# A change to a kernel

A Trainium2 kernel in raw Bass. Each change is traced through the code before it is run; then its result is given, and at the end why.

## The inputs

The reference program's inputs, by name, type and shape:

~~~text
x: float32 [8, 256, 256]
ctx_1024: float32 [8, 256, 256]
g_xattn: float32 [1]
g_ffn: float32 [1]
L0_xattn_Wq: float32 [256, 256]
L0_xattn_Wk: float32 [256, 256]
L0_xattn_Wv: float32 [256, 256]
L0_ffn_Wg: float32 [8, 256]
L0_ffn_W1: float32 [8, 512, 256]
L0_ffn_b1: float32 [8, 512]
L0_ffn_A1: float32 [8, 16, 256]
L0_ffn_B1: float32 [8, 512, 16]
L0_ffn_W2: float32 [8, 256, 512]
L0_ffn_b2: float32 [8, 256]
L0_ffn_A2: float32 [8, 16, 512]
L0_ffn_B2: float32 [8, 256, 16]
L0_ffn_W3: float32 [8, 512, 256]
L0_ffn_b3: float32 [8, 512]
L0_ffn_A3: float32 [8, 16, 256]
L0_ffn_B3: float32 [8, 512, 16]
~~~

## The kernel

This version passes the check below. Parts that the changes do not touch are left out, as marked.

~~~python
from contextlib import ExitStack
import numpy as np
import concourse.bass as bass
from concourse import mybir
F32 = mybir.dt.float32
F32R = mybir.dt.float32r
BF16 = mybir.dt.bfloat16
I32 = mybir.dt.int32
U32 = mybir.dt.uint32
ALU = mybir.AluOpType
ACT = mybir.ActivationFunctionType
AX = mybir.AxisListType.X
P = 128
B, S, D = 8, 256, 256
E, HID, R, K = 8, 512, 16, 2
TOK = B * S
NJ = TOK // P
CH = D // P
HC = HID // P
TPB = S // P
NT_SLOTS = TOK * K // P + E - 1
XBUF = 4
KJ = K * NJ
EPS = 1e-5
GAMMA = 0.96875
KINDS = 3
WCOL = CH * HID
# ... lines 28 to 34 stand in the diff
C_TILE = C_HI + KJ
C_E = C_TILE + NT_SLOTS
C_P = C_E + E
C_PAD = C_P + 1
C_END = C_PAD + 1
# ... lines 40 to 45 stand in the diff
        def sb(stack, name, shape, dt=F32):
            return stack.enter_context(nc.sbuf_tensor(name, shape, dt))
        def sem(name):
            return whole.enter_context(nc.semaphore(name))
        bank = [whole.enter_context(nc.psum_tensor(f"bank{i}", [P, 512], F32)) for i in range(8)]
        WH = sb(whole, "WH", [P, E * KINDS * WCOL], F32R)
        WL = sb(whole, "WL", [P, E * KINDS * WCOL], BF16)
        ident = sb(whole, "ident", [P, P])
        cst = sb(whole, "cst", [P, C_END])
        tg = sb(whole, "tg", [P, 2])
        M2 = sb(whole, "M2", [P, NJ, K])
# ... lines 57 to 67 stand in the diff
        xn = sb(early, "xn", [P, TPB, D])
        xnT = sb(early, "xnT", [P, CH, S])
        xn2 = [sb(early, f"xn2_{p}", [P, TPB, D]) for p in range(2)]
        xn2T = sb(early, "xn2T", [P, CH, S])
        qT = sb(early, "qT", [P, 2, S])
        kT = sb(early, "kT", [P, 2, S])
        v = [sb(early, f"v{p}", [P, TPB, D]) for p in range(2)]
# ... lines 75 to 101 stand in the diff
        CNT = sb(route, "CNT", [P, E, NJ]); INC = sb(route, "INC", [P, E, NJ])
        ti = sb(route, "ti", [P, E], I32); ts = sb(route, "ts", [P, E], I32)
        nt = sb(route, "nt", [P, E]); tend = sb(route, "tend", [P, E]); base = sb(route, "base", [P, E])
        one8 = sb(route, "one8", [P, E])
        Z = sb(route, "Z", [P, E, NJ]); PO = sb(route, "PO", [P, E, NJ])
        PK = sb(route, "PK", [P, K, E, NJ]); pos = sb(route, "pos", [P, K, NJ])
        posi = sb(route, "posi", [P, KJ], I32); sli = sb(route, "sli", [P, KJ], I32)
        tli = sb(route, "tli", [P, KJ], I32)
        slf = sb(route, "slf", [P, KJ]); tlf = sb(route, "tlf", [P, KJ])
# ... lines 111 to 122 left out
        xh = [sb(tiles, f"xh{p}", [P, D], F32R) for p in range(2)]
        xl = [sb(tiles, f"xl{p}", [P, D], F32R) for p in range(2)]
        xb = [sb(tiles, f"xb{p}", [P, D], BF16) for p in range(2)]
        sl = sb(tiles, "sl", [P, HID]); g = sb(tiles, "g", [P, HID])
        gh = sb(tiles, "gh", [P, HID], F32R); gl = sb(tiles, "gl", [P, HID], F32R)
        gb = sb(tiles, "gb", [P, HID], BF16)
        ys = [sb(tiles, f"ys{p}", [P, D]) for p in range(2)]
        yk = [[sb(tiles, f"yk{p}{k}", [P, TPB, D]) for k in range(K)] for p in range(2)]
        tiles.close()
# ... lines 132 to 148 stand in the diff
        s_top, s_two = sem("s_top"), sem("s_two")
        s_r = sem("s_r")
        s_braw, s_bzero, s_b = sem("s_braw"), sem("s_bzero"), sem("s_b")
        s_H, s_rank, s_at, s_slots = sem("s_H"), sem("s_rank"), sem("s_at"), sem("s_slots")
        s_routed, s_e2, s_dl = sem("s_routed"), sem("s_e2"), sem("s_dl")
        s_X2 = sem("s_X2")
        s_gi, s_si = sem("s_gi"), sem("s_si")
        s_xg = [sem(f"s_xg{q}") for q in range(XBUF)]
        s_xT, s_xh, s_xl, s_xb = sem("s_xT"), sem("s_xh"), sem("s_xl"), sem("s_xb")
        s_h1, s_h3, s_silu, s_g = sem("s_h1"), sem("s_h3"), sem("s_silu"), sem("s_g")
        s_gT, s_gh, s_gl, s_gb = sem("s_gT"), sem("s_gh"), sem("s_gl"), sem("s_gb")
        s_y, s_ys = sem("s_y"), sem("s_ys")
        s_scat = [sem(f"s_scat{p}") for p in range(2)]
        s_yk = [sem(f"s_yk{p}") for p in range(2)]
# ... lines 163 to 169 stand in the diff
            with engine.Fori(1, B // 2) as r:
                for u in range(2):
                    step(2 * r + u, u, True, True, True)
            step(B, 0, False, True, True)
            step(B + 1, 1, False, False, True)
        def tile_steps(engine, step):
            turns = (NT_SLOTS - XBUF - (XBUF - 1)) // XBUF
            for i in range(XBUF):
                step(i, i, i == 0, True)
            with engine.Fori(1, turns + 1) as r:
                for q in range(XBUF):
                    step(XBUF * r + q, q, False, True)
            for i in range(XBUF * (turns + 1), NT_SLOTS):
                step(i, i % XBUF, False, i + 1 < NT_SLOTS)
        def half(s, u):
            return (s - u) // 2
        def pos_wait(eng, sm, val):
            if not isinstance(val, int) or val > 0:
# ... lines 188 to 234 stand in the diff
            for slot in range(3):
                sp.dma_start(braw[32 * slot:32 * slot + E, :], biases).then_inc(s_braw, 16)
            sp.dma_start(X2[:], x2_d.rearrange("(j p) d -> p j d", p=P)).then_inc(s_X2, 16)
            sp.wait_ge(s_scat[0], 16 * ((NT_SLOTS + 1) // 2))
            sp.wait_ge(s_scat[1], 16 * (NT_SLOTS // 2))
            def load(b, p):
                for k in range(K):
                    sp.dma_start(yk[p][k][:], y_d[bass.ds(k * TOK + b * S, S), :].rearrange("(t p) d -> p t d", p=P)
                                 ).then_inc(s_yk[p], 16)
            def store(b):
                sp.wait_ge(s_fin, b + 1)
                settle(sp)
                sp.dma_start(out[b].rearrange("(t p) d -> p t d", p=P), X2[:, bass.ds(b * TPB, TPB), :]).then_inc(s_outd, 16)
            load(0, 0)
            load(1, 1)
            with sp.Fori(0, B // 2 - 1) as r:
                for p in range(2):
                    store(2 * r + p)
                    load(2 * r + p + 2, p)
            store(B - 2)
            store(B - 1)
            sp.wait_ge(s_outd, 16 * B)
# ... lines 257 to 274 stand in the diff
                for t in range(TPB):
                    for c in range(CH):
                        last = nc.tensor.transpose(pT[:, c * S + t * P:c * S + (t + 1) * P], src[:, t, c * P:(c + 1) * P],
# ... lines 278 to 283 stand in the diff
                    for m in range(2):
                        for c in range(CH):
# ... lines 286 to 291 stand in the diff
                    for kb in range(TPB):
                        o, n = kb * S, S - kb * P
                        for m in range(2):
                            last = nc.tensor.matmul(pS[:, o:o + n], kT[:, m, kb * P:(kb + 1) * P], qT[:, m, kb * P:S],
# ... lines 296 to 309 stand in the diff
                    pe.wait_ge(s_v, s)
                    pos_wait(pe, s_x2, s - 1)
                    nc.tensor.matmul(pO[:, 0:D], ret[:, 0:P], vv[:, 0, :], start=True, stop=True)
                    nc.tensor.matmul(pO[:, D:2 * D], ret[:, P:2 * P], vv[:, 0, :], start=True, stop=False)
# ... lines 314 to 334 stand in the diff
                        pe.wait_ge(s_L, s - 2)
                    for t in range(TPB):
                        for c in range(CH):
                            last = nc.tensor.matmul(pL[:, t * E:(t + 1) * E], xn2T[:, c, t * P:(t + 1) * P], wg[:, c, :],
# ... lines 339 to 345 stand in the diff
            nc.tensor.matmul(pK[:, 0:P], tri[:], Hf, start=True, stop=True)
            nc.tensor.matmul(pQ[:, 0:P], ones[:], Hf, start=True, stop=True).then_inc(s_rank, 1)
            for kj in range(KJ):
                if kj % (KJ // 4) == 0:
                    pe.wait_ge(s_at, kj // (KJ // 4) + 1)
                last = nc.tensor.matmul(pV[:, 0:3 * NT_SLOTS], BS[:, kj, :], AT[:, kj].rearrange("p a i -> p (a i)"),
# ... lines 352 to 363 left out
            def up(dst, i, p, e, kind, sig):
                if kind == 0:
                    pos_wait(pe, s_silu, i)
# ... lines 367 to 375 left out
                last.then_inc(sig, 1)
# ... lines 377 to 381 left out
            def down(i, e):
                pos_wait(pe, s_ys, i)
# ... lines 384 to 394 left out
            def tile(i, q, first, more):
# ... lines 396 to 403 left out
                if not first:
                    down(i - 1, expert(i - 1))
            pe.wait_ge(s_routed, 1)
            pe.wait_ge(s_b, 1)
            x_transposes(0, 0)
            tile_steps(pe, tile)
            g_transposes(NT_SLOTS - 1)
# ... lines 411 to 453 stand in the diff
            pX, pH1, pG = bank[0], bank[1], bank[3]
            def x_parts(i, p):
                act.wait_ge(s_xT, i + 1)
                pos_wait(act, s_h3, i - 1)
                nc.scalar.activation(xh[p][:], pX[:, 0:D], ACT.Copy).then_inc(s_xh, 1)
                nc.scalar.activation(xb[p][:], pX[:, 0:D], ACT.Copy).then_inc(s_xb, 1)
            def g_parts(i):
                act.wait_ge(s_gT, i + 1)
                pos_wait(act, s_y, i)
                nc.scalar.activation(gh[:], pG[:, :], ACT.Copy).then_inc(s_gh, 1)
                act.wait_ge(s_gh, i + 1)
                nc.scalar.activation(gb[:], gh[:].bitcast(F32), ACT.Copy).then_inc(s_gb, 1)
            def tile(i, q, first, more):
# ... lines 467 to 469 left out
                if not first:
                    g_parts(i - 1)
                act.wait_ge(s_h1, i + 1)
                pos_wait(act, s_g, i)
                nc.scalar.activation(sl[:], pH1[:, :], ACT.Silu).then_inc(s_silu, 1)
            act.wait_ge(s_routed, 1)
            x_parts(0, 0)
            tile_steps(act, tile)
# ... lines 478 to 521 stand in the diff
            for slot in range(3):
                part = SEL[32 * slot:32 * slot + E, :, :]
                nc.gpsimd.affine_select(out=part, in_=part, compare_op=ALU.not_equal, fill=1.0, base=0,
                                        pattern=[[-1, E], [0, P]], channel_multiplier=1).then_inc(s_bzero, 1)
            pool.wait_ge(s_bzero, 5)
            pool.wait_ge(s_braw, 48)
            nc.gpsimd.tensor_copy(bhi[:], braw[:]).then_inc(s_bzero, 1)
            nc.gpsimd.tensor_copy(B3[:], braw[:]).then_inc(s_bzero, 1)
            pool.wait_ge(s_bzero, 7)
            nc.gpsimd.tensor_tensor(braw[:], braw[:], bhi[:], ALU.subtract).then_inc(s_bzero, 1)
            pool.wait_ge(s_bzero, 8)
            nc.gpsimd.tensor_copy(bmid[:], braw[:]).then_inc(s_bzero, 1)
            pool.wait_ge(s_bzero, 9)
            nc.gpsimd.tensor_copy(B3[32:64, :], braw[32:64, :]).then_inc(s_bzero, 1)
            pool.wait_ge(s_bzero, 10)
            nc.gpsimd.tensor_tensor(B3[64:96, :], braw[64:96, :], bmid[64:96, :], ALU.subtract).then_inc(s_b, 1)
            pool.wait_ge(s_b, 1)
            def gather(i, q):
                pos_wait(pool, s_xT, i - XBUF + 1)
# ... lines 541 to 543 left out
                nc.gpsimd.tensor_copy(gi[p][:], gidx[:, bass.ds(i, 1)]).then_inc(s_gi, 1)
# ... lines 545 to 549 left out
            def scatter(i, p):
                if not isinstance(i, int) or i >= 2:
                    pool.wait_ge(s_scat[p], 16 * half(i, p))
                nc.gpsimd.tensor_copy(si[p][:], sidx[:, bass.ds(i, 1)]).then_inc(s_si, 1)
# ... lines 554 to 562 left out
            def tile(i, q, first, more):
                if not isinstance(i, int) or i + XBUF - 1 < NT_SLOTS:
                    gather(i + (XBUF - 1), (q + XBUF - 1) % XBUF)
                if not first:
                    scatter(i - 1, (q + 1) % 2)
            tile_steps(pool, tile)
# ... lines 569 to 582 stand in the diff
                    last = nc.vector.tensor_tensor(dst[:], bankt[:, :].rearrange("p (m t) -> p m t", m=2), t, ALU.mult)
                last.then_inc(sig, 1)
            def stats(src, st, mv, sig, n):
                for t in range(TPB):
                    last = nc.vector.bn_stats(st[:, t, :], src[:, t, :])
                last.then_inc(s_ln, 1)
                dve.wait_ge(s_ln, n + 1)
                settle(dve)
# ... lines 591 to 646 stand in the diff
                    nc.vector.tensor_copy(L8[:], pL[:, 0:TPB * E].rearrange("p (t e) -> p t e", t=TPB)).then_inc(s_L, 1)
                    dve.wait_ge(s_L, b + 1)
                    settle(dve)
                    for t in range(TPB):
# ... lines 651 to 653 left out
                    settle(dve)
                    for t in range(TPB):
                        last = nc.vector.max_index(I8[:, t, :], M8[:, t, :], L8[:, t, :])
                    last.then_inc(s_top, 1)
                    dve.wait_ge(s_top, 2 * b + 2)
# ... lines 659 to 665 stand in the diff
                done[0] += 1
                ins.then_inc(s_r, 1)
                dve.wait_ge(s_r, done[0])
# ... lines 669 to 675 stand in the diff
            nc.vector.memset(one8[:], 1.0)
            then(nc.vector.tensor_copy(idxf[:], I2[:].rearrange("p j k -> p k j")))
            for k in range(K):
                last = nc.vector.tensor_tensor(OH[:, k], col(C_E, E).unsqueeze(2).to_broadcast([P, E, NJ]),
                                               idxf[:, k].unsqueeze(1).to_broadcast([P, E, NJ]), ALU.is_equal)
            then(last)
            nc.vector.tensor_tensor(H[:], OH[:, 0], OH[:, 1], ALU.add).then_inc(s_H, 1)
# ... lines 683 to 731 left out
            nc.vector.scalar_tensor_tensor(sidx[:], nh[:], col(C_PAD, 1), val[:], ALU.mult, ALU.add).then_inc(s_routed, 1)
            pX, pH3, pG, pY = bank[0], bank[2], bank[3], bank[4]
            def x_rest(i, p):
                dve.wait_ge(s_xh, i + 1)
                dve.wait_ge(s_xb, i + 1)
                nc.vector.tensor_tensor(xl[p][:], pX[:, 0:D], xh[p][:].bitcast(F32), ALU.subtract).then_inc(s_xl, 1)
            def g_rest(i):
                dve.wait_ge(s_gh, i + 1)
                nc.vector.tensor_tensor(gl[:], pG[:, :], gh[:].bitcast(F32), ALU.subtract).then_inc(s_gl, 1)
            def product(i):
                dve.wait_ge(s_silu, i + 1)
                dve.wait_ge(s_h3, i + 1)
                nc.vector.tensor_tensor(g[:], pH3[:, :], sl[:], ALU.mult).then_inc(s_g, 1)
            def result(i, p):
                dve.wait_ge(s_y, i + 1)
                if not isinstance(i, int) or i >= 2:
                    dve.wait_ge(s_scat[p], 16 * half(i, p))
                nc.vector.tensor_copy(ys[p][:], pY[:, 0:D]).then_inc(s_ys, 1)
# ... lines 750 to 775 left out
def shape_tables():
    f = np.float32
    base = (np.arange(0, D, 2, dtype=f) + f(0.4 * D)) / f(1.4 * D)
    at = np.arange(S, dtype=f)
    scale = np.power(base[None, :], (at[:, None] / f(512.0))).astype(f)
    freqs = (f(1.0) / np.power(f(10000.0), np.arange(D // 2, dtype=f) / f(D // 2))).astype(f)
    angle = (at[:, None] * freqs[None, :]).astype(f)
    sin, cos = np.sin(angle).astype(f), np.cos(angle).astype(f)
    inv = f(1.0) / scale
    tabs = np.stack([cos * scale, sin * scale, cos * inv, sin * inv], 0)
# ... lines 786 to 792 stand in the diff
    c[:, C_TRI:C_TRI + P] = p[:, None] < p[None, :]
    c[:, C_IOTA:C_IOTA + P] = p[None, :]
    c[:, C_SEG:C_SEG + P] = (p % NJ != 0)[None, :]
    c[:, C_HI:C_HI + KJ] = np.arange(KJ)[None, :]
    c[:, C_TILE:C_TILE + NT_SLOTS] = np.arange(NT_SLOTS)[None, :]
    c[:, C_E:C_E + E] = np.arange(E)[None, :]
# ... lines 799 to 801 left out
def kernel(**inputs):
    import concourse.bacc as bacc
    from concourse.bass_utils import run_bass_kernel_spmd
    a = {k: np.asarray(v) for k, v in inputs.items()}
    order = np.concatenate([np.arange(0, D, 2), np.arange(1, D, 2)])
    chunks = lambda w: w.reshape(-1, P, w.shape[-1]).transpose(1, 0, 2).reshape(P, -1)
    qkv = np.stack([chunks(a["L0_xattn_Wq"].T[:, order]), chunks(a["L0_xattn_Wk"].T[:, order]),
                    chunks(a["L0_xattn_Wv"].T)], 1)
# ... lines 810 to 817 stand in the diff
        "ctxT": a["ctx_1024"].transpose(0, 2, 1).reshape(B, CH, P, S).transpose(0, 2, 1, 3),
        "wqkv": qkv.reshape(P, 3, CH, D),
        "tables": tabs,
        "mask": mask,
        "gates_in": np.broadcast_to(np.concatenate([a["g_xattn"], a["g_ffn"]])[None, :], (P, 2)),
        "w_all": w_all,
        "lora": lora,
        "biases": np.concatenate([f("b1"), f("b3"), f("b2")], 1),
# ... lines 826 to 836 left out
~~~

## The check

Each version is built for the chip and then run in the instruction-level simulator with its race detector on. The run must end, and the outputs must be finite and agree with the reference within bounds. A version can fail by a data race, a semaphore race, a deadlock, NaN or inf, wrong values, a read of memory that it has not written, or a refusal by the build. The simulator fills memory that was never written with NaN and refuses most reads of bytes that still belong to an earlier tile.

## Change 1, to the kernel above

~~~diff
--- before.py
+++ after.py
@@ -28,7 +28,9 @@
 UNITS = 2 * KINDS
 UC = WCOL // 2
 LCOL = D + HID
-LROWS = 3 * 32
+LROWS = 3 * R
+NSTAGE = 4
+BROWS = 3 * 32
 BCOL = 2 * HID + D
 C_TRI, C_IOTA, C_SEG = 0, P, 2 * P
 C_HI = 3 * P
@@ -40,6 +42,7 @@
 def flamingo(nc, x, ctxT, wqkv, tables, mask, gates_in, w_all, lora, biases, wgT, ident_in, consts, out):
     xn2_d = nc.dram_tensor("xn2_rows", (TOK, D), F32, kind="Internal").ap()
     x2_d = nc.dram_tensor("x2_rows", (TOK, D), F32, kind="Internal").ap()
+    lora_d = nc.dram_tensor("lora_parts", (3, E * R, KINDS * LCOL), F32, kind="Internal").ap()
     y_d = nc.dram_tensor("y_rows", (K * TOK, D), F32, kind="Internal").ap()
     whole = ExitStack()
     with whole:
@@ -57,11 +60,10 @@
         I2 = sb(whole, "I2", [P, NJ, K])
         early = ExitStack()
         tab = sb(early, "tab", [P, 4, S])
-        msk = sb(early, "msk", [P, 3 * P])
+        msk = sb(early, "msk", [P, 2 * P])
         wq = sb(early, "wq", [P, 3, CH, D])
         wg = sb(early, "wg", [P, CH, E])
         gin = sb(early, "gin", [P, 2])
-        eps_t = sb(early, "eps_t", [P, 1])
         xs = [sb(early, f"xs{p}", [P, TPB, D]) for p in range(2)]
         x2 = [sb(early, f"x2_{p}", [P, TPB, D]) for p in range(2)]
         cx = [sb(early, f"cx{p}", [P, CH, S]) for p in range(2)]
@@ -75,27 +77,28 @@
         ret = sb(early, "ret", [P, 3 * P])
         tA = sb(early, "tA", [P, 2, S])
         tB = sb(early, "tB", [P, 2, S])
-        stage = [sb(early, f"stage{i}", [P, UC]) for i in range(3)]
-        LR = sb(early, "LR", [LROWS, LCOL])
-        LS = sb(early, "LS", [LROWS, LCOL], F32R)
+        stage = [sb(early, f"stage{i}", [P, UC]) for i in range(NSTAGE)]
+        LS = [sb(early, f"LS{i}", [LROWS, LCOL], F32R) for i in range(2)]
         st1 = sb(early, "st1", [P, TPB, 6]); mv1 = sb(early, "mv1", [P, TPB, 2])
-        sd1 = sb(early, "sd1", [P, TPB]); rs1 = sb(early, "rs1", [P, TPB])
+        eps_t = sb(early, "eps_t", [P, 1])
+        sd1 = sb(early, "sd1", [P, TPB]); sd2 = sb(early, "sd2", [P, TPB])
+        rs1 = sb(early, "rs1", [P, TPB]); nm1 = sb(early, "nm1", [P, TPB])
         st2 = sb(early, "st2", [P, TPB, 6]); mv2 = sb(early, "mv2", [P, TPB, 2])
-        sd2 = sb(early, "sd2", [P, TPB]); rs2 = sb(early, "rs2", [P, TPB])
+        rs2 = sb(early, "rs2", [P, TPB]); nm2 = sb(early, "nm2", [P, TPB])
         L8 = sb(early, "L8", [P, TPB, E])
         M8 = sb(early, "M8", [P, TPB, 8])
         I8 = sb(early, "I8", [P, TPB, 8], U32)
         early.close()
-        SEL = sb(whole, "SEL", [LROWS, E, P], BF16)
-        B3 = sb(whole, "B3", [LROWS, BCOL], BF16)
+        SEL = sb(whole, "SEL", [BROWS, E, P], BF16)
+        B3 = sb(whole, "B3", [BROWS, BCOL], BF16)
         X2 = sb(whole, "X2", [P, NJ, D])
         gate = sb(whole, "gate", [P, K, NJ])
         gidx = sb(whole, "gidx", [P, NT_SLOTS], U32)
         sidx = sb(whole, "sidx", [P, NT_SLOTS], U32)
         eid = sb(whole, "eid", [1, NT_SLOTS], I32)
         route = ExitStack()
-        braw = sb(route, "braw", [LROWS, BCOL]); bmid = sb(route, "bmid", [LROWS, BCOL], BF16)
-        bhi = sb(route, "bhi", [LROWS, BCOL], BF16)
+        braw = sb(route, "braw", [BROWS, BCOL]); bmid = sb(route, "bmid", [BROWS, BCOL], BF16)
+        bhi = sb(route, "bhi", [BROWS, BCOL], BF16)
         tri = sb(route, "tri", [P, P], BF16); ones = sb(route, "ones", [P, P], BF16)
         idxf = sb(route, "idxf", [P, K, NJ])
         OH = sb(route, "OH", [P, K, E, NJ], BF16); H = sb(route, "H", [P, E, NJ], BF16)
@@ -132,17 +135,17 @@
         s_waited = sem("s_waited")
         s_tab, s_gin, s_cst = sem("s_tab"), sem("s_gin"), sem("s_cst")
         s_xload, s_ctx = [sem(f"s_xload{p}") for p in range(2)], [sem(f"s_ctx{p}") for p in range(2)]
-        s_stage = [sem(f"s_stage{i}") for i in range(3)]
-        s_lraw, s_lzero = sem("s_lraw"), sem("s_lzero")
-        s_store = sem("s_store")
+        s_stage = [sem(f"s_stage{i}") for i in range(NSTAGE)]
+        s_lraw, s_lhi, s_lpart, s_lstore = sem("s_lraw"), sem("s_lhi"), sem("s_lpart"), sem("s_lstore")
+        s_ls = [sem(f"s_ls{i}") for i in range(2)]
+        s_store = [sem(f"s_store{p}") for p in range(2)]
         s_eps, s_tg = sem("s_eps"), sem("s_tg")
-        s_lhi, s_lfix = sem("s_lhi"), sem("s_lfix")
         s_unit, s_add, s_wh, s_wl = sem("s_unit"), sem("s_add"), sem("s_wh"), sem("s_wl")
         s_kproj, s_vproj, s_qproj = sem("s_kproj"), sem("s_vproj"), sem("s_qproj")
         s_krot, s_qrot, s_kT, s_qT, s_v = sem("s_krot"), sem("s_qrot"), sem("s_kT"), sem("s_qT"), sem("s_v")
         s_scores, s_ret, s_out, s_x2 = sem("s_scores"), sem("s_ret"), sem("s_out"), sem("s_x2")
-        s_mv1, s_sd1, s_xn, s_xnTp, s_xnT = sem("s_mv1"), sem("s_sd1"), sem("s_xn"), sem("s_xnTp"), sem("s_xnT")
-        s_mv2, s_sd2, s_xn2, s_xn2Tp, s_xn2T = (sem("s_mv2"), sem("s_sd2"), sem("s_xn2"), sem("s_xn2Tp"),
+        s_mv1, s_sd1, s_nm1, s_xn, s_xnTp, s_xnT = sem("s_mv1"), sem("s_sd1"), sem("s_nm1"), sem("s_xn"), sem("s_xnTp"), sem("s_xnT")
+        s_mv2, s_sd2, s_nm2, s_xn2, s_xn2Tp, s_xn2T = (sem("s_mv2"), sem("s_sd2"), sem("s_nm2"), sem("s_xn2"), sem("s_xn2Tp"),
                                                  sem("s_xn2T"))
         s_logit, s_L = sem("s_logit"), sem("s_L")
         s_ln = sem("s_ln")
@@ -163,7 +166,9 @@
         s_sum, s_fin = sem("s_sum"), sem("s_fin")
         s_outd = sem("s_outd")
         block = whole.enter_context(nc.Block())
-        pK, pQ, pV, pT, pS, pO, pW, pL = bank
+        pK, pQ, pV, pT, pS, pO = bank[:6]
+        pW = bank[6:8]
+        pL = pS[:, 3 * P:3 * P + TPB * E]
         def batch_steps(engine, step):
             for s in (0, 1):
                 step(s, s % 2, True, s >= 1, False)
@@ -188,47 +193,82 @@
                 eng.wait_ge(sm, val)
         def settle(eng):
             eng.sem_inc(s_waited, 1)
+        lspace = lambda e: WH[:, e * KINDS * WCOL:e * KINDS * WCOL + KINDS * LCOL]
+        lraw = lspace(E - 1).bitcast(F32)
+        lpart = [lspace(E - 2 - i) for i in range(3)]
+        lA = [(k * LCOL, k * LCOL + (D if k < 2 else HID)) for k in range(KINDS)]
+        lB = [(lA[k][1], (k + 1) * LCOL) for k in range(KINDS)]
         w_dst = lambda t, e, m: t[:, bass.ds((e * UNITS + m) * UC, UC)]
         @block.sync
         def _(sp):
+            sp.sem_inc(s_store[0], 32)
+            sp.sem_inc(s_store[1], 32)
+            def load_x(t, u):
+                pos_wait(sp, s_x2, t - 1)
+                settle(sp)
+                if not isinstance(t, int) or t >= 2:
+                    sp.wait_ge(s_store[1 - u], 32 * ((t + u) // 2))
+                    settle(sp)
+                sp.dma_start(xs[u][:], x[t]).then_inc(s_xload[u], 16)
+            def load_ctx(t, u):
+                pos_wait(sp, s_vproj, t - 1)
+                settle(sp)
+                sp.dma_start(cx[u][:], ctxT[t]).then_inc(s_ctx[u], 16)
+            def load_units(s, u, kind):
+                i = s * KINDS + kind
+                lb = (u * KINDS + kind) % 2
+                pos_wait(sp, s_unit, 2 * i - 2)
+                if isinstance(i, int) and i == 0:
+                    sp.wait_ge(s_lstore, 48)
+                settle(sp)
+                for slot in range(3):
+                    sp.dma_start(LS[lb][slot * R:(slot + 1) * R, :].bitcast(F32),
+                                 lora_d[slot, bass.ds(s * R, R), kind * LCOL:(kind + 1) * LCOL]).then_inc(s_ls[lb], 16)
+                for m in (2 * kind, 2 * kind + 1):
+                    pos_wait(sp, s_wl, s * UNITS + m - NSTAGE + 1)
+                    settle(sp)
+                    b = (u * UNITS + m) % NSTAGE
+                    sp.dma_start(stage[b][:], w_all[s, m]).then_inc(s_stage[b], 16)
+            sp.dma_start(gin[:], gates_in).then_inc(s_gin, 16)
+            load_x(0, 0)
+            sp.dma_start(cx[0][:], ctxT[0]).then_inc(s_ctx[0], 16)
             sp.dma_start(wq[:], wqkv).then_inc(s_tab, 16)
+            sp.dma_start(ident[:], ident_in).then_inc(s_tab, 16)
             sp.dma_start(tab[:], tables).then_inc(s_tab, 16)
             sp.dma_start(msk[:], mask).then_inc(s_tab, 16)
             sp.dma_start(wg[:], wgT).then_inc(s_tab, 16)
-            sp.dma_start(ident[:], ident_in).then_inc(s_tab, 16)
-            sp.dma_start(gin[:], gates_in).then_inc(s_gin, 16)
+            def turn(t, u):
+                more = not isinstance(t, int) or t < B
+                units = not isinstance(t, int) or t <= B
+                done = not isinstance(t, int) or t >= 2
+                q = u
+                if more:
+                    load_ctx(t, u)
+                if units:
+                    load_units(t - 1, 1 - u, 0)
+                if more:
+                    load_x(t, u)
+                if done:
+                    rows = bass.ds((t - 2) * S, S)
+                    sp.wait_ge(s_x2, t - 1)
+                    settle(sp)
+                    sp.dma_start(x2_d[rows, :].rearrange("(t p) d -> p t d", p=P), x2[q][:]).then_inc(s_store[q], 16)
+                if units:
+                    load_units(t - 1, 1 - u, 1)
+                    load_units(t - 1, 1 - u, 2)
+                if done:
+                    sp.wait_ge(s_xn2, t - 1)
+                    settle(sp)
+                    sp.dma_start(xn2_d[rows, :].rearrange("(t p) d -> p t d", p=P), xn2[q][:]).then_inc(s_store[q], 16)
+            turn(1, 1)
+            with sp.Fori(1, B // 2) as r:
+                for u in range(2):
+                    turn(2 * r + u, u)
+            turn(B, 0)
+            turn(B + 1, 1)
             sp.dma_start(cst[:], consts).then_inc(s_cst, 16)
-            sp.wait_ge(s_lzero, 1)
-            def step(s, u, one, two, three):
-                if one:
-                    pos_wait(sp, s_vproj, s - 1)
-                    settle(sp)
-                    sp.dma_start(cx[u][:], ctxT[s]).then_inc(s_ctx[u], 16)
-                    pos_wait(sp, s_x2, s - 1)
-                    settle(sp)
-                    sp.dma_start(xs[u][:], x[s]).then_inc(s_xload[u], 16)
-                    for m in range(UNITS):
-                        n = s * UNITS + m
-                        if m % 2 == 0:
-                            i = s * KINDS + m // 2
-                            pos_wait(sp, s_lfix, 2 * i)
-                            settle(sp)
-                            for slot in range(3):
-                                sp.dma_start(LR[32 * slot:32 * slot + R, :], lora[s, m // 2]).then_inc(s_lraw, 16)
-                        pos_wait(sp, s_wl, n - 2)
-                        settle(sp)
-                        sp.dma_start(stage[m % 3][:], w_all[s, m]).then_inc(s_stage[m % 3], 16)
-                if three:
-                    b = s - 2
-                    sp.wait_ge(s_x2, b + 1)
-                    settle(sp)
-                    sp.dma_start(x2_d[bass.ds(b * S, S), :].rearrange("(t p) d -> p t d", p=P), x2[u][:]).then_inc(s_store, 16)
-                    sp.wait_ge(s_xn2, b + 1)
-                    settle(sp)
-                    sp.dma_start(xn2_d[bass.ds(b * S, S), :].rearrange("(t p) d -> p t d", p=P), xn2[u][:]).then_inc(s_store, 16)
-                    sp.wait_ge(s_store, 32 * (b + 1))
-                    settle(sp)
-            batch_steps(sp, step)
+            for q in range(2):
+                sp.wait_ge(s_store[q], 32 * (B // 2 + 1))
             sp.wait_ge(s_wl, E * UNITS)
             sp.wait_ge(s_L, B)
             sp.wait_ge(s_bzero, 1)
@@ -257,18 +297,20 @@
         @block.tensor
         def _(pe):
             pe.wait_ge(s_tab, 5 * 16)
-            def unit(s, m):
+            def unit(s, u, m):
                 kind, n = m // 2, s * UNITS + m
+                i, lb = s * KINDS + kind, (u * KINDS + kind) % 2
                 if m % 2 == 0:
-                    pe.wait_ge(s_lfix, 2 * (s * KINDS + kind + 1))
-                pos_wait(pe, s_add, n)
+                    pe.wait_ge(s_ls[lb], 48 * ((i - lb) // 2 + 1))
+                pos_wait(pe, s_add, n - 1)
+                L = LS[lb]
                 if kind < 2:
                     c = m % 2
-                    last = nc.tensor.matmul(pW[:, :], LS[:, c * P:(c + 1) * P], LS[:, D:LCOL], start=True, stop=True)
+                    last = nc.tensor.matmul(pW[m % 2][:, :], L[:, c * P:(c + 1) * P], L[:, D:LCOL], start=True, stop=True)
                 else:
-                    for i in range(2):
-                        c = 2 * (m % 2) + i
-                        last = nc.tensor.matmul(pW[:, i * D:(i + 1) * D], LS[:, c * P:(c + 1) * P], LS[:, HID:LCOL],
+                    for h in range(2):
+                        c = 2 * (m % 2) + h
+                        last = nc.tensor.matmul(pW[m % 2][:, h * D:(h + 1) * D], L[:, c * P:(c + 1) * P], L[:, HID:LCOL],
                                                 start=True, stop=True)
                 last.then_inc(s_unit, 1)
             def transposes(src, sig):
@@ -278,6 +320,10 @@
                                                    ident[:])
                 last.then_inc(sig, 1)
             def step(s, u, one, two, three):
+                def units(*ms):
+                    for m in ms:
+                        unit(s, u, m)
+                late = isinstance(s, int) and s == 0
                 if one:
                     pe.wait_ge(s_ctx[u], 16 * (half(s, u) + 1))
                     pos_wait(pe, s_krot, s)
@@ -286,6 +332,9 @@
                             last = nc.tensor.matmul(pK[:, m * S:(m + 1) * S], wq[:, 1, c, m * P:(m + 1) * P], cx[u][:, c, :],
                                                     start=(c == 0), stop=(c == CH - 1))
                     last.then_inc(s_kproj, 1)
+                if three:
+                    pe.wait_ge(s_xn2, s - 1)
+                    transposes(xn2[u], s_xn2Tp)
                 if two:
                     pe.wait_ge(s_kT, 2 * s)
                     pe.wait_ge(s_qT, 2 * s)
@@ -296,14 +345,12 @@
                                                     start=(m == 0), stop=(m == 1))
                     last.then_inc(s_scores, 1)
                 if one:
-                    unit(s, 0)
-                    pos_wait(pe, s_v, s)
-                    for t in range(TPB):
-                        for c in range(CH):
-                            last = nc.tensor.matmul(pV[:, t * D:(t + 1) * D], cx[u][:, c, t * P:(t + 1) * P], wq[:, 2, c, :],
-                                                    start=(c == 0), stop=(c == CH - 1))
-                    last.then_inc(s_vproj, 1)
-                    unit(s, 1)
+                    if not late:
+                        units(0, 1)
+                    if three:
+                        pe.wait_ge(s_xn2T, s - 1)
+                    pe.wait_ge(s_xn, s + 1)
+                    transposes(xn, s_xnTp)
                 if two:
                     vv = v[1 - u]
                     pe.wait_ge(s_ret, s)
@@ -314,21 +361,14 @@
                     nc.tensor.matmul(pO[:, D:2 * D], ret[:, 2 * P:3 * P], vv[:, 1, :], start=False, stop=True
                                      ).then_inc(s_out, 1)
                 if one:
-                    pe.wait_ge(s_xn, s + 1)
-                    transposes(xn, s_xnTp)
-                    unit(s, 2)
-                    pe.wait_ge(s_xnT, s + 1)
-                if three:
-                    pe.wait_ge(s_xn2, s - 1)
-                    transposes(xn2[u], s_xn2Tp)
-                if one:
-                    unit(s, 3)
-                    for m in range(2):
+                    if not late:
+                        units(2)
+                    pos_wait(pe, s_v, s)
+                    for t in range(TPB):
                         for c in range(CH):
-                            last = nc.tensor.matmul(pQ[:, m * S:(m + 1) * S], wq[:, 0, c, m * P:(m + 1) * P], xnT[:, c, :],
+                            last = nc.tensor.matmul(pV[:, t * D:(t + 1) * D], cx[u][:, c, t * P:(t + 1) * P], wq[:, 2, c, :],
                                                     start=(c == 0), stop=(c == CH - 1))
-                    last.then_inc(s_qproj, 1)
-                    unit(s, 4)
+                    last.then_inc(s_vproj, 1)
                 if three:
                     pe.wait_ge(s_xn2T, s - 1)
                     if not one:
@@ -339,7 +379,16 @@
                                                     start=(c == 0), stop=(c == CH - 1))
                     last.then_inc(s_logit, 1)
                 if one:
-                    unit(s, 5)
+                    if not late:
+                        units(3)
+                    pe.wait_ge(s_xnT, s + 1)
+                    pos_wait(pe, s_qrot, s)
+                    for m in range(2):
+                        for c in range(CH):
+                            last = nc.tensor.matmul(pQ[:, m * S:(m + 1) * S], wq[:, 0, c, m * P:(m + 1) * P], xnT[:, c, :],
+                                                    start=(c == 0), stop=(c == CH - 1))
+                    last.then_inc(s_qproj, 1)
+                    units(*((0, 1, 2, 3) if late else ()), 4, 5)
             batch_steps(pe, step)
             Hf = H[:].rearrange("p e j -> p (e j)")
             pe.wait_ge(s_H, 1)
@@ -411,43 +460,60 @@
             down(NT_SLOTS - 1, expert(NT_SLOTS - 1))
         @block.scalar
         def _(act):
+            act.dma_start(lraw, lora).then_inc(s_lraw, 16)
+            act.wait_ge(s_eps, 1)
             act.wait_ge(s_gin, 16)
             nc.scalar.activation(tg[:], gin[:], ACT.Tanh).then_inc(s_tg, 1)
-            act.wait_ge(s_eps, 1)
-            def lora_hi(s, kind):
-                i = s * KINDS + kind
-                act.wait_ge(s_lraw, 48 * (i + 1))
-                pos_wait(act, s_unit, 2 * i)
-                nc.scalar.activation(LS[:, :], LR[:, :], ACT.Copy).then_inc(s_lhi, 1)
-            def weight_hi(s, m):
+            def rounded_factors():
+                act.wait_ge(s_lraw, 16)
+                nc.scalar.activation(lpart[0], lraw, ACT.Copy).then_inc(s_lhi, 1)
+                for part, cols in ((1, lB), (2, lA)):
+                    for a, b in cols:
+                        last = nc.scalar.activation(lpart[part][:, a:b], lraw[:, a:b], ACT.Copy)
+                    last.then_inc(s_lpart, 1)
+                act.wait_ge(s_lpart, 2 + 2 * KINDS)
+                for part in range(3):
+                    act.dma_start(lora_d[part], lpart[part].bitcast(F32)).then_inc(s_lstore, 16)
+            def weight_hi(s, u, m):
                 act.wait_ge(s_add, s * UNITS + m + 1)
-                nc.scalar.activation(w_dst(WH, s, m), stage[m % 3][:], ACT.Copy).then_inc(s_wh, 1)
+                nc.scalar.activation(w_dst(WH, s, m), stage[(u * UNITS + m) % NSTAGE][:], ACT.Copy).then_inc(s_wh, 1)
+            def normal(src, rs, nm, dst, sig):
+                for t in range(TPB):
+                    last = nc.scalar.activation(dst[:, t, :], src[:, t, :], ACT.Identity, scale=rs[:, t:t + 1],
+                                                bias=nm[:, t:t + 1])
+                last.then_inc(sig, 1)
             def step(s, u, one, two, three):
                 if one:
-                    lora_hi(s, 0)
                     act.wait_ge(s_mv1, s + 1)
                     nc.scalar.activation(sd1[:], mv1[:, :, 1], ACT.Sqrt, bias=eps_t[:]).then_inc(s_sd1, 1)
-                    act.wait_ge(s_vproj, s + 1)
-                    pos_wait(act, s_out, s - 1)
-                    nc.scalar.activation(v[u][:].rearrange("p t d -> p (t d)"), pV[:, :], ACT.Copy).then_inc(s_v, 1)
-                    weight_hi(s, 0)
-                    weight_hi(s, 1)
-                    lora_hi(s, 1)
-                    act.wait_ge(s_xnTp, s + 1)
-                    pos_wait(act, s_qproj, s)
-                    nc.scalar.activation(xnT[:].rearrange("p c t -> p (c t)"), pT[:, :], ACT.Copy).then_inc(s_xnT, 1)
-                if two:
-                    act.wait_ge(s_mv2, s)
-                    nc.scalar.activation(sd2[:], mv2[:, :, 1], ACT.Sqrt, bias=eps_t[:]).then_inc(s_sd2, 1)
+                    act.wait_ge(s_nm1, s + 1)
+                    pos_wait(act, s_xnTp, s)
+                    normal(xs[u], rs1, nm1, xn, s_xn)
+                if isinstance(s, int) and s == 0:
+                    rounded_factors()
                 if three:
                     act.wait_ge(s_xn2Tp, s - 1)
                     nc.scalar.activation(xn2T[:].rearrange("p c t -> p (c t)"), pT[:, :], ACT.Copy).then_inc(s_xn2T, 1)
+                late = isinstance(s, int) and s == 0
                 if one:
-                    weight_hi(s, 2)
-                    weight_hi(s, 3)
-                    lora_hi(s, 2)
-                    weight_hi(s, 4)
-                    weight_hi(s, 5)
+                    if not late:
+                        weight_hi(s, u, 0)
+                        weight_hi(s, u, 1)
+                    act.wait_ge(s_xnTp, s + 1)
+                    nc.scalar.activation(xnT[:].rearrange("p c t -> p (c t)"), pT[:, :], ACT.Copy).then_inc(s_xnT, 1)
+                    act.wait_ge(s_vproj, s + 1)
+                    nc.scalar.activation(v[u][:].rearrange("p t d -> p (t d)"), pV[:, :], ACT.Copy).then_inc(s_v, 1)
+                if two:
+                    q = 1 - u
+                    if not one:
+                        act.wait_ge(s_store[q], 32 * (B // 2))
+                    act.wait_ge(s_mv2, s)
+                    nc.scalar.activation(sd2[:], mv2[:, :, 1], ACT.Sqrt, bias=eps_t[:]).then_inc(s_sd2, 1)
+                    act.wait_ge(s_nm2, s)
+                    normal(x2[q], rs2, nm2, xn2[q], s_xn2)
+                if one:
+                    for m in range(0 if late else 2, UNITS):
+                        weight_hi(s, u, m)
             batch_steps(act, step)
             act.wait_ge(s_dl, 1)
             nc.scalar.activation(e2[:], dl[:], ACT.Exp).then_inc(s_e2, 1)
@@ -478,44 +544,36 @@
             g_parts(NT_SLOTS - 1)
         @block.gpsimd
         def _(pool):
-            nc.gpsimd.memset(LR[:, :], 0.0).then_inc(s_lzero, 1)
-            nc.gpsimd.memset(eps_t[:], EPS).then_inc(s_eps, 1)
-            def lora_lo(s, kind):
-                i = s * KINDS + kind
-                a = D if kind < 2 else HID
-                pool.wait_ge(s_lhi, i + 1)
-                pos_wait(pool, s_wl, s * UNITS + 2 * kind)
-                for n, (rows, c0, c1) in enumerate(((32, 0, a), (64, a, LCOL))):
-                    part = (slice(rows, rows + R), slice(c0, c1))
-                    nc.gpsimd.tensor_tensor(LS[part], LR[part], LS[part].bitcast(F32), ALU.subtract).then_inc(s_lfix, 1)
-                    pool.wait_ge(s_lfix, 2 * i + n + 1)
-            def weight_lo(s, m):
+            def weight_lo(s, u, m):
                 pool.wait_ge(s_wh, s * UNITS + m + 1)
-                nc.gpsimd.tensor_tensor(w_dst(WL, s, m), stage[m % 3][:], w_dst(WH, s, m).bitcast(F32),
+                nc.gpsimd.tensor_tensor(w_dst(WL, s, m), stage[(u * UNITS + m) % NSTAGE][:], w_dst(WH, s, m).bitcast(F32),
                                         ALU.subtract).then_inc(s_wl, 1)
             def rotated(dst, sig):
                 nc.gpsimd.tensor_tensor(dst[:, 0, :], tA[:, 0, :], tB[:, 1, :], ALU.subtract).then_inc(sig, 1)
                 nc.gpsimd.tensor_tensor(dst[:, 1, :], tA[:, 1, :], tB[:, 0, :], ALU.add).then_inc(sig, 1)
+            nc.gpsimd.memset(eps_t[:], EPS).then_inc(s_eps, 1)
+            pool.wait_ge(s_lhi, 1)
+            for a, b in lB:
+                nc.gpsimd.tensor_tensor(lpart[2][:, a:b], lraw[:, a:b], lpart[0][:, a:b].bitcast(F32), ALU.subtract
+                                        ).then_inc(s_lpart, 1)
             def step(s, u, one, two, three):
                 if one:
-                    lora_lo(s, 0)
                     pool.wait_ge(s_krot, s + 1)
                     if two:
                         pool.wait_ge(s_scores, s)
                     rotated(kT, s_kT)
-                    weight_lo(s, 0)
-                    weight_lo(s, 1)
-                    lora_lo(s, 1)
-                    weight_lo(s, 2)
-                    weight_lo(s, 3)
-                    lora_lo(s, 2)
+                    late = isinstance(s, int) and s == 0
+                    if not late:
+                        for m in range(4):
+                            weight_lo(s, u, m)
                     pool.wait_ge(s_qrot, s + 1)
                     rotated(qT, s_qT)
-                    weight_lo(s, 4)
-                    weight_lo(s, 5)
+                    for m in range(0 if late else 4, UNITS):
+                        weight_lo(s, u, m)
             batch_steps(pool, step)
             pool.wait_ge(s_L, B)
-            pool.wait_ge(s_store, 32 * B)
+            for q in range(2):
+                pool.wait_ge(s_store[q], 32 * (B // 2 + 1))
             nc.gpsimd.memset(braw[:, :], 0.0).then_inc(s_bzero, 1)
             nc.gpsimd.memset(SEL[:], 0.0).then_inc(s_bzero, 1)
             pool.wait_ge(s_bzero, 2)
@@ -569,14 +627,11 @@
             scatter(NT_SLOTS - 1, (NT_SLOTS - 1) % 2)
         @block.vector
         def _(dve):
-            dve.wait_ge(s_tab, 5 * 16)
-            dve.wait_ge(s_tg, 1)
-            dve.wait_ge(s_cst, 16)
-            def add(s, m):
-                n = s * UNITS + m
+            def add(s, u, m):
+                n, b = s * UNITS + m, (u * UNITS + m) % NSTAGE
                 dve.wait_ge(s_unit, n + 1)
-                dve.wait_ge(s_stage[m % 3], 16 * (2 * s + m // 3 + 1))
-                nc.vector.tensor_tensor(stage[m % 3][:], pW[:, :], stage[m % 3][:], ALU.add).then_inc(s_add, 1)
+                dve.wait_ge(s_stage[b], 16 * ((n - b) // NSTAGE + 1))
+                nc.vector.tensor_tensor(stage[b][:], pW[m % 2][:, :], stage[b][:], ALU.add).then_inc(s_add, 1)
             def rotate(bankt, which, sig):
                 for dst, row in ((tA, 0), (tB, 1)):
                     t = tab[:, which + row, :].unsqueeze(1).to_broadcast([P, 2, S])
@@ -591,56 +646,58 @@
                 for t in range(TPB):
                     last = nc.vector.bn_aggr(mv[:, t, :], st[:, t, :])
                 last.then_inc(sig, 1)
-            def normal(src, mv, sd, rs, dst, sig, n):
+            def scales(mv, sd, rs, nm, sig, n):
                 nc.vector.reciprocal(rs[:], sd[:]).then_inc(s_ln, 1)
                 dve.wait_ge(s_ln, n + 1)
-                for t in range(TPB):
-                    last = nc.vector.tensor_scalar(dst[:, t, :], src[:, t, :], mv[:, t, 0:1], rs[:, t:t + 1],
-                                                   ALU.subtract, ALU.mult)
-                last.then_inc(sig, 1)
+                nc.vector.scalar_tensor_tensor(nm[:], mv[:, :, 0], -1.0, rs[:], ALU.mult, ALU.mult).then_inc(sig, 1)
+            dve.wait_ge(s_xload[0], 16)
+            stats(xs[0], st1, mv1, s_mv1, 0)
+            dve.wait_ge(s_sd1, 1)
+            scales(mv1, sd1, rs1, nm1, s_nm1, 1)
+            dve.wait_ge(s_lhi, 1)
+            for a, b in lA:
+                nc.vector.tensor_tensor(lpart[1][:, a:b], lraw[:, a:b], lpart[0][:, a:b].bitcast(F32), ALU.subtract
+                                        ).then_inc(s_lpart, 1)
+            dve.wait_ge(s_tab, 5 * 16)
+            dve.wait_ge(s_tg, 1)
             def step(s, u, one, two, three):
-                ln = 4 * s - 2 if not isinstance(s, int) else (0 if s == 0 else 4 * s - 2)
-                if not one:
-                    ln = 4 * B - 2
+                first = isinstance(s, int) and s == 0
+                ln = 4 * s - 2
                 if one:
+                    if not first:
+                        dve.wait_ge(s_xload[u], 16 * (half(s, u) + 1))
+                        dve.wait_ge(s_xn, s)
+                        stats(xs[u], st1, mv1, s_mv1, ln)
+                        dve.wait_ge(s_sd1, s + 1)
+                        scales(mv1, sd1, rs1, nm1, s_nm1, ln + 1)
+                        ln = ln + 2
                     dve.wait_ge(s_kproj, s + 1)
                     pos_wait(dve, s_qT, 2 * s)
                     rotate(pK, 2, s_krot)
                 if two:
                     dve.wait_ge(s_scores, s)
                     pos_wait(dve, s_out, s - 1)
-                    nc.vector.tensor_tensor(ret[:], pS[:, 0:3 * P], msk[:], ALU.mult).then_inc(s_ret, 1)
-                if one:
-                    dve.wait_ge(s_xload[u], 16 * (half(s, u) + 1))
-                    stats(xs[u], st1, mv1, s_mv1, ln)
-                    add(s, 0)
-                    dve.wait_ge(s_sd1, s + 1)
-                    pos_wait(dve, s_xnTp, s)
-                    normal(xs[u], mv1, sd1, rs1, xn, s_xn, ln + 1)
-                    add(s, 1)
-                    ln = ln + 2
+                    nc.vector.tensor_tensor(ret[:, 0:2 * P], pS[:, 0:2 * P], msk[:], ALU.mult)
+                    nc.vector.tensor_tensor(ret[:, 2 * P:3 * P], pS[:, 2 * P:3 * P], msk[:, 0:P], ALU.mult).then_inc(s_ret, 1)
+                if one and not first:
+                    add(s, u, 0)
+                    add(s, u, 1)
                 if two:
                     q = 1 - u
                     if not one:
-                        dve.wait_ge(s_store, 32 * (s - 2))
+                        dve.wait_ge(s_store[q], 32 * (B // 2))
                     dve.wait_ge(s_out, s)
                     nc.vector.scalar_tensor_tensor(x2[q][:].rearrange("p t d -> p (t d)"), pO[:, :], tg[:, 0:1],
                                                    xs[q][:].rearrange("p t d -> p (t d)"), ALU.mult, ALU.add
                                                    ).then_inc(s_x2, 1)
                     dve.wait_ge(s_x2, s)
+                    pos_wait(dve, s_xn2, s - 1)
                     stats(x2[q], st2, mv2, s_mv2, ln)
-                    if one:
-                        add(s, 2)
+                if one and not first:
+                    add(s, u, 2)
+                if two:
                     dve.wait_ge(s_sd2, s)
-                    normal(x2[q], mv2, sd2, rs2, xn2[q], s_xn2, ln + 1)
-                elif one:
-                    add(s, 2)
-                if one:
-                    add(s, 3)
-                    dve.wait_ge(s_qproj, s + 1)
-                    dve.wait_ge(s_kT, 2 * (s + 1))
-                    rotate(pQ, 0, s_qrot)
-                    add(s, 4)
+                    scales(mv2, sd2, rs2, nm2, s_nm2, ln + 1)
                 if three:
                     b = s - 2
                     dve.wait_ge(s_logit, b + 1)
@@ -659,7 +716,13 @@
                     nc.vector.tensor_copy(M2[:, bass.ds(b * TPB, TPB), :], M8[:, :, 0:K]).then_inc(s_two, 1)
                     nc.vector.tensor_copy(I2[:, bass.ds(b * TPB, TPB), :], I8[:, :, 0:K]).then_inc(s_two, 1)
                 if one:
-                    add(s, 5)
+                    if not first:
+                        add(s, u, 3)
+                    dve.wait_ge(s_qproj, s + 1)
+                    dve.wait_ge(s_kT, 2 * (s + 1))
+                    rotate(pQ, 0, s_qrot)
+                    for m in range(0 if first else 4, UNITS):
+                        add(s, u, m)
             batch_steps(dve, step)
             done = [0]
             def then(ins):
@@ -669,7 +732,9 @@
             col = lambda c, n: cst[:, c:c + n]
             dve.wait_ge(s_two, 2 * B)
             dve.wait_ge(s_wl, E * UNITS)
-            dve.wait_ge(s_store, 32 * B)
+            for q in range(2):
+                dve.wait_ge(s_store[q], 32 * (B // 2 + 1))
+            dve.wait_ge(s_cst, 16)
             nc.vector.tensor_tensor(dl[:], M2[:, :, 1], M2[:, :, 0], ALU.subtract).then_inc(s_dl, 1)
             nc.vector.tensor_copy(tri[:], col(C_TRI, P))
             nc.vector.memset(ones[:], 1.0)
@@ -786,7 +851,7 @@
     tabs = np.ascontiguousarray(tabs.transpose(2, 0, 1)).astype(f)
     u, v = np.arange(S, dtype=f)[None, :], np.arange(P, dtype=f)[:, None]
     first = np.where(u >= v, np.power(f(GAMMA), np.maximum(u - v, 0)), 0).astype(f)
-    return tabs, np.ascontiguousarray(np.concatenate([first, first[:, 0:P]], 1))
+    return tabs, first
 def routing_constants():
     c = np.zeros((P, C_END), np.float32)
     p = np.arange(P)
@@ -810,8 +875,8 @@
     f = lambda n: a["L0_ffn_" + n]
     w_all = np.stack([np.stack([chunks(f("W1")[e].T), chunks(f("W3")[e].T), chunks(f("W2")[e].T)]) for e in range(E)])
     w_all = w_all.reshape(E, KINDS, P, 2, UC).transpose(0, 1, 3, 2, 4).reshape(E, UNITS, P, UC)
-    lora = np.stack([np.stack([np.concatenate([f("A1")[e], f("B1")[e].T], 1), np.concatenate([f("A3")[e], f("B3")[e].T], 1),
-                               np.concatenate([f("A2")[e], f("B2")[e].T], 1)]) for e in range(E)])
+    lora = np.concatenate([np.concatenate([f("A1")[e], f("B1")[e].T, f("A3")[e], f("B3")[e].T, f("A2")[e], f("B2")[e].T], 1)
+                           for e in range(E)])
     tabs, mask = shape_tables()
     arrays = {
         "x": a["x"].reshape(B, TPB, P, D).transpose(0, 2, 1, 3),
~~~

### Trace

1. The diff in order.
 - Constants: LROWS becomes 48, NSTAGE 4, BROWS 96.
 - DRAM `lora_d` is new. `msk` shrinks to 256 columns, `stage` grows to 4 buffers, and `LS` is two 48-row buffers. `LR` goes; `nm1`/`nm2` come.
 - Semaphores: `s_ls`, `s_lpart`, `s_lstore`, `s_nm1`, `s_nm2`, and per-parity `s_store`.
 - `pW` is banks 6 and 7; `pL` moves into `pS` at columns 384..400.
 - SP is rewritten as `turn`. PE, ACT, Pool and DVE steps are reordered, and ACT now does the normalization.
 - Host: the mask and `lora` are laid out anew.

2. Space, in bytes per partition. WH 98304, WL 49152, ident 512, cst 465*4 = 1860, tg 8, M2 128 and I2 128 give 150092. Early: tab 4096, msk 1024, wq 6144, wg 64, gin 8, xs/x2/cx 12288, xn/xnT/xn2/xn2T 10240, qT/kT/v 8192, ret 1536, tA/tB 4096, stage 8192, LS 6144, small tiles 372, in all 62396. The sum is 212488 against about 208 KiB. Rounding each small tile to 32 bytes adds about 300, still inside.

3. Factor setup. `lraw` occupies expert 7's part of WH and `lpart[0..2]` experts 6, 5 and 4; 3*768 = 2304 columns fit in 3072. ACT loads `lraw`, copies it to `lpart[0]` and raises `s_lhi`. DVE writes `lpart[1]` on `lA`, Pool `lpart[2]` on `lB`, ACT the complementary columns. `s_lpart` gets 2 from ACT, 3 from DVE and 3 from Pool; the wait is 2+2*3 = 8, met only by all of them. Slots are hi/hi, lo/hi and hi/lo, as the split product needs, and every column is written.

4. Does `weight_hi` for expert 4 overwrite `lpart[2]` while its store reads it? SP waits `s_lstore` 48 before the first `LS` load; PE waits `s_ls`, DVE `s_unit`, ACT `s_add`. The chain orders it. `lora_d` is written before its first read by the same wait.

5. LS and stage counts. `i = 3s+kind`; `lb = (3u+kind)%2` agrees with i mod 2. Reload i waits `s_unit` 2i-2, the units of i-2. PE waits 48*((i-lb)//2+1): i=0 gives 48, i=2 gives 96, i=23 gives 576. Stage `b=(6u+m)%4` equals n mod 4, since two steps make 12. The load waits `s_wl` n-3, so n-4 is consumed; DVE waits 16*((n-b)//4+1). No two loads share a semaphore in flight beyond the three counted together. `pW[m%2]` is rewritten after `s_add` n-1, which covers n-2.

6. Trip 0 for deadlock. DVE does stats and scales for xs[0] before `s_tab`; ACT needs only `s_mv1`, `s_nm1`. `rounded_factors` needs DVE and Pool, both already waiting on `s_lhi`. PE does K, xn transposes, V and Q, then all six units. SP in `turn(1,1)` waits at kind 2 for `s_unit` 2 and `s_wl` 1 and 2; nothing in step 0 needs a later load than those. It proceeds.

7. Middle trip, s=4 (turn 5). `load_ctx(5)` waits `s_vproj` 4. `load_units(4,0,0)` precedes `load_x(5)`, which waits `s_x2` 4; DVE's x2 in step 4 comes after `add` 0 and 1, which need only kind 0. `add` 2 follows x2 and kind 1 follows that wait, so the orders agree. Kind 2 waits `s_wl` 25 and 26: weights 0 and 1 of step 4. Pool's weights 2 and 3 wait ACT's, which follow xn2; xn2 follows DVE's scales after `add` 2, and PE issues unit 2 after the output product. No cycle. Last: turn(9,1) waits `s_x2` 8 and `s_xn2` 8, produced in step 8.

8. `s_store`. Each starts at 32 by SP. Turn 2 waits s_store[1] 32; turn 5 waits s_store[0] 96, batches 0 and 2. DVE's x2[0] write in step 5 follows `s_xload`, so the store of batch 2 is closed. Step 8 waits s_store[1] 128: 32 plus batches 1, 3, 5. The end is 160 = 32+4*32. The Trainium skill's DMA rules say a DMA semaphore must be 0 at first DMA use, while here it is 32. The printed arithmetic still admits no early pass: the preset is SP's own and every wait needs all landed increments. This remains a risk.

9. Is bank 4 shared unsafely? PE logits of step s follow `pe.wait_ge(s_ret, s)`, so DVE's read of scores is finished. PE scores of step s+1 wait `s_qT` 2(s+1); Pool raises that after DVE's `rotate(pQ)`, which DVE issues after the `L8` copy raised `s_L`. In step 8 `s_qT` 16 follows batch 5's copy; `s_L` 6 and then 7 are waited before the tail logits. A `start` there clears the bank's bits, but as the Trainium skill's PSUM page says it clears no data, and no group is open across it.

10. Removed waits. ACT's `pos_wait(act, s_qproj, s)` before xnT: `s_xnTp` s+1 comes from PE after the earlier Q product, and the skill's TensorE page says MATMULs complete in program order. The dropped `s_out` before `v[u]` closes the same way through `s_vproj`. pT: PE waits `s_xn2T` before the xn transposes and `s_xnT` before Q, hence before the next xn2 transposes. pQ gains `s_qrot`.

11. LayerNorm. `s_ln` is 2 after the preamble; step 1 uses n = 2,3,4,5; step 7 ends at 30; step 8's ln = 30 matches. `dve.wait_ge(s_xn, s)` and `pos_wait(dve, s_xn2, s - 1)` guard rs, nm and mv. x*rs + (-mean*rs) is the old value. The mask's third block equals its first 128 columns, so ret is unchanged.

12. Reused early space: Pool's memsets follow `s_L` and both `s_store` totals; DVE's routing writes follow `s_two`, `s_wl` and both `s_store` totals. ACT's last reads of x2, rs2 and nm2 lead into the xn2 store and are covered; LS and stage are covered by `s_wl`. `cst` has its own wait before `tri`.

13. Operands. LS is filled by DMA through an F32 view, same size, with already rounded parts; partitions 16 and 32 start only DMAs, while the matmul takes 48 rows from 0. Pool touches no PSUM. No printed line refuses these.

14. Forecast: no fault follows from the printed lines. The riskiest new access is `pL` inside the scores bank, closed by `pe.wait_ge(s_ret, s)` and by `pe.wait_ge(s_qT, 2 * s)`. The preset of `s_store` and the tight space leave some doubt. A pass is expected.

Verdict before the run: it passes the check (chance of passing: 77 in 100).

### Result

The version passed the check.

## Why change 1 passed

A near version failed with a data race:

~~~text
PsumBankConflict: PSUM bank conflict (core 0): PE WRITE(bank4) and the earlier DVE READ(bank4) both use PSUM bank 4, partitions 0-31, and nothing orders them: the earlier instruction is DVE instruction #246 and engine PE is only synchronized with DVE instructions through #245.
Prior Instruction I-4017 : DVE TensorCopy wait:S[s_logit]>=7 out=[dt.float32@L8_set:[[16, 128], [1, 16]]] in=[dt.float32@bank4_set+384:[[512, 128], [1, 16]]]  update:S[s_L]++1
[cut]
~~~

From that version to this one:

~~~diff
--- before.py
+++ after.py
@@ -372,4 +372,6 @@
                 if three:
                     pe.wait_ge(s_xn2T, s - 1)
+                    if not one:
+                        pe.wait_ge(s_L, s - 2)
                     for t in range(TPB):
                         for c in range(CH):
~~~

The tightest place is bank 4: `pL = pS[:, 3 * P:3 * P + TPB * E]` puts the logits in the scores bank, at columns 384 to 399. DVE's `L8` copy must finish before PE writes that bank again.

For batches 0 to 5 this holds through `s_qT`. DVE waits `s_L`, then runs `rotate(pQ, 0, s_qrot)`; Pool raises `s_qT`; PE's next scores wait `pe.wait_ge(s_qT, 2 * s)`. Step B+1 = 9 has no scores and no `s_ret` wait. There the context line `pe.wait_ge(s_L, s - 2)`, a wait for 7, orders the batch 7 logits after the batch 6 copy.

The near version lacks that line. Its message names DVE's `TensorCopy` with `S[s_logit]>=7` reading `bank4_set+384`, which is batch 6. The PE write is not named; it is likely the batch 7 logits. PE's other wait, `s_xn2T` 8, goes back through ACT to DVE's `scales` of step 8, issued just before that copy; that fits "only synchronized with DVE instructions through #245".

The same line stood in the passing kernel, where `pL` was bank 7. The rule comes from the message, and the Trainium skill's PSUM page agrees: two engines on one bank and quadrant must be ordered. The simulator pass settles nothing about a chip.

The trace in hindsight. The forecast was right. Step 9 decided it, with "`s_L` 6 and then 7 are waited before the tail logits".

Step 14 is false in "closed by `pe.wait_ge(s_ret, s)` and by `pe.wait_ge(s_qT, 2 * s)`": in step 9 `two` is False, so PE runs neither, and only the `s_L` wait for 7 covers the batch 6 copy. The trace's step 9 is false for that same loop step in "PE logits of step s follow `pe.wait_ge(s_ret, s)`": loop step 9 has no such wait, and the last read of scores is closed by the `s_ret` wait for 8 in loop step 8.

Step 6 is false in "ACT needs only `s_mv1`, `s_nm1`": ACT first waits `s_eps` 1 and `s_gin` 16 as well. Pool's first memset and SP's first DMA supply them, so no cycle follows.

Step 2's rounding to 32 bytes was a guess. The result settles that the build found space and that the checker accepts `s_store` preset to 32; the preset on a chip is not run.

To carry over. When a PSUM tile moves into a bank that another product uses, check each later write to that bank against the last read, separately for the tail steps in which the usual ordering waits are skipped.
